# A change to a kernel

A Trainium2 kernel in raw Bass. Each change is traced through the code before it is run; then its result is given, and at the end why.

## The inputs

From the reference program:

~~~python
kernel_name = 'mk_sandwich_d2_jaxref_r4_6c1d9b'
~~~

The reference program's inputs, by name, type and shape:

~~~text
L0_attn_x: float32 [4, 1024, 256]
L0_attn_qkv_w: float32 [768, 256]
L0_attn_qkv_b: float32 [768]
L0_attn_out_w: float32 [256, 256]
L0_attn_out_b: float32 [256]
L0_ffn_W1: float32 [1024, 256]
L0_ffn_b1: float32 [1024]
L0_ffn_W2: float32 [256, 1024]
L0_ffn_b2: float32 [256]
L1_attn_Wq: float32 [1024, 256]
L1_attn_Wk: float32 [1024, 256]
L1_attn_Wv: float32 [1024, 256]
L1_attn_Wo: float32 [256, 1024]
L1_attn_Wg: float32 [1024, 256]
L1_attn_Wog: float32 [1024, 256]
L1_attn_Wd: float32 [16, 256]
L1_attn_bd: float32 [16]
L1_attn_norm_w: float32 [1024]
L1_ffn_gate_W: float32 [256, 8]
L1_ffn_W1: float32 [8, 256, 128]
L1_ffn_b1: float32 [8, 128]
L1_ffn_W2: float32 [8, 128, 256]
L1_ffn_b2: float32 [8, 256]
L1_ffn_Ws1: float32 [256, 128]
L1_ffn_bs1: float32 [128]
L1_ffn_Ws2: float32 [128, 256]
L1_ffn_bs2: float32 [256]
L1_ffn_route_scale: float32 []
~~~

## The kernel

This version passes the check below. Parts that the changes do not touch are left out, as marked.

~~~python
from contextlib import ExitStack
import numpy as np
import concourse.bass as bass
from concourse import mybir
F32 = mybir.dt.float32
F32R = mybir.dt.float32r
BF16 = mybir.dt.bfloat16
ALU = mybir.AluOpType
ACT = mybir.ActivationFunctionType
AX = mybir.AxisListType
P = 128
BATCH, SEQ, D = 4, 1024, 256
# ... lines 13 to 18 left out
AH, AD = 16, 16
# ... lines 20 to 34 left out
HID = GH * GD
J = HID // P
# ... lines 37 to 66 left out
def first(i, n):
    return isinstance(i, int) and i < n
def wait_past(eng, sem, value):
    if not isinstance(value, int) or value > 0:
        eng.wait_ge(sem, value)
def tokens(x):
    return x.rearrange("(i n p) c -> i p n c", p=P, n=NT)
def row(x):
    return x.rearrange("(a c) -> a c", a=1).to_broadcast([P, x.shape[0]])
# ... lines 76 to 85 left out
def normalize_with(nc, dve, x, xn, mv, rs, rs_ready, rs_count, xn_ready):
    dve.wait_ge(rs_ready, rs_count)
    for n in range(NT):
        nc.vector.tensor_scalar(xn[:, n, :], x[:, n, :], mv[:, n, 0:1], rs[:, 1, n:n + 1],
                                ALU.subtract, ALU.mult).then_inc(xn_ready, 1)
# ... lines 91 to 120 left out
    def sem(self, name):
        self.taken.append(self.nc.alloc_semaphore(f"{self.name}_{name}"))
        return self.taken[-1]
    def sems(self, name, n):
        return [self.sem(f"{name}{k}") for k in range(n)]
def phase_qkv(nc, x, w_t, bias, bias_cols, ident_d, parts, stacks):
    with ExitStack() as ctx:
# ... lines 128 to 180 left out
        def _(dve):
# ... lines 182 to 187 left out
            def normalize_x(i, u):
                if not first(i, 1):
                    dve.wait_ge(turned, KD * i)
                normalize_with(nc, dve, xin[:, u, :, :], xn, mv, rs, rs_ready, i + 1, xn_ready)
            def take_turned(i, u):
                for k in range(KD):
                    dve.wait_ge(xhi_ready, KD * i + k + 1)
                    nc.vector.tensor_tensor(xlo[:, u, k, :], psT[:, k, :], xhi[:, u, k, :],
                                            ALU.subtract).then_inc(xlo_ready, 1)
            def low_part(i, u, mt):
                dve.wait_ge(hi_ready, 4 * i + mt + 1)
                nc.vector.scalar_tensor_tensor(part[:, u, mt, 1, :], psQ[:, mt, :], b_in[:, mt:mt + 1],
                                               part[:, u, mt, 0, :], ALU.add, ALU.subtract).then_inc(lo_ready, 1)
            def take_values(i, u, pair):
                dve.wait_ge(v_done, 2 * i + pair + 1)
                ns = slice(2 * pair, 2 * pair + 2)
                nc.vector.tensor_tensor(va[:, NT * i + 2 * pair:NT * i + 2 * pair + 2, :, 1:VC],
                                        psV[:, ns, :].rearrange("p n (h d) -> p n h d", d=AD),
                                        b_v[:, :].rearrange("p (n h d) -> p n h d", n=1, d=AD).to_broadcast([P, 2, AH, AD]),
# ... lines 207 to 210 left out
            nc.vector.tensor_tensor(wlo[:, :, :], w[:, :, :], whi[:, :, :], ALU.subtract).then_inc(wlo_ready, 1)
            take_turned(0, 0)
            dve.wait_ge(b_ready, 32)
            def body(i, u, last):
# ... lines 215 to 224 left out
                if first(i, 1):
# ... lines 226 to 230 left out
        def _(pe):
            def turn_in(i):
                pe.wait_ge(xn_ready, NT * (i + 1))
                if not first(i, 1):
# ... lines 235 to 240 left out
            def body(i, u, last):
                pe.wait_ge(xlo_ready, KD * (i + 1))
                for mt in range(4):
                    if not first(i, 1):
# ... lines 245 to 252 left out
                for n in range(NT):
                    if n % 2 == 0 and not first(i, 1):
# ... lines 255 to 263 left out
        def _(act):
            def take_turned(i, u):
                for k in range(KD):
                    act.wait_ge(turned, KD * i + k + 1)
                    nc.scalar.copy(xhi[:, u, k, :], psT[:, k, :]).then_inc(xhi_ready, 1)
            act.wait_ge(w_in, 16 * KD)
            nc.scalar.copy(whi[:, :, :], w[:, :, :]).then_inc(whi_ready, 1)
            take_turned(0, 0)
            act.wait_ge(b_ready, 32)
            def body(i, u, last):
                for mt in range(4):
                    act.wait_ge(qk_done, 4 * i + mt + 1)
                    if mt == 0 and not first(i, 2):
# ... lines 277 to 283 left out
        def _(pool):
            minus_half(nc, pool, half, half_set)
            inverse_root(nc, pool, rs, half, ln_step, LN, rs_ready)
            def body(i, u, last):
                if not last:
                    inverse_root(nc, pool, rs, half, ln_step, LN * (i + 2), rs_ready)
                if first(i, 1):
# ... lines 291 to 345 left out
class Ffn:
    def __init__(self, nc, m, stacks, pt_at, beside_at, ident, psM, psSO):
# ... lines 348 to 361 left out
        self.wo, self.b_o, self.b_y = part.sb("wo", [P, KD, D]), part.sb("b_o", [P, D]), part.sb("b_y", [P, D])
# ... lines 363 to 402 left out
def phase_attention_ffn_gla(nc, stacks, dens, att_t, x, wo_t, bo, w1_t, b1_cols, w2_t, b2, ident_d, x_out, gla_arrays):
    with ExitStack() as ctx:
# ... lines 405 to 454 left out
        def _(sp):
# ... lines 456 to 463 left out
            def sums(u, w):
# ... lines 465 to 469 left out
                sp.dma_start(rb[:, w, :], dens[w].rearrange("(j a c) -> j a c", j=HG, a=1).to_broadcast([HG, VW, ST])
# ... lines 471 to 486 left out
            def ffn_loads(u):
# ... lines 488 to 492 left out
                if at == 2:
                    sp.dma_start(f_.wo[:, :, :], wo_t.rearrange("(k p) o -> p k o", p=P)).then_inc(f_.first_in, 16)
# ... lines 495 to 508 left out
            def body(b, g, last):
                for qh in range(QH):
                    u = unit(b, g, qh)
                    start = first(u, 1)
# ... lines 513 to 521 left out
                    if not (last and qh == 1):
                        rows(*unit_after(b, g, qh), None if first(u, 2) else u - 2)
                    else:
                        sp.wait_ge(on_ready, u - 1)
                    if not first(u, 2):
# ... lines 527 to 560 left out
        def _(dve):
# ... lines 562 to 580 left out
            def limits():
                dve.wait_ge(f_.summed, 1)
                nc.vector.tensor_scalar(f_.limit[:, 0, :], f_.psT[:, 0, 0:2], 1.0 / (FF * D), 1e-8, ALU.mult,
                                        ALU.max).then_inc(f_.limits, 1)
                dve.wait_ge(f_.limits, 1)
                nc.vector.tensor_scalar(f_.limit[:, 0, :], f_.limit[:, 0, :], 0.5, None, ALU.mult).then_inc(f_.limits, 1)
                dve.wait_ge(f_.limits, 2)
                nc.vector.tensor_scalar(f_.limit[:, 1, :], f_.limit[:, 0, :], -1.0, None, ALU.mult).then_inc(f_.limits, 1)
# ... lines 589 to 594 left out
            def ternary(n, w, tern):
                dve.wait_ge(f_.limits, 4 + n)
                nc.vector.scalar_tensor_tensor(tern[:, :, :].rearrange("p k o -> p (k o)"), w[:, :], f_.limit[:, 0, n:n + 1],
                                               f_.wx[:, :], ALU.is_gt, ALU.subtract).then_inc(f_.w_ready, 1)
# ... lines 599 to 609 left out
            def shift_xin(i):
                dve.wait_ge(f_.shift1_ready, i + 1)
                dve.wait_ge(f_.x_in, 16 * (i + 1))
                for n in range(NT):
                    nc.vector.tensor_scalar(f_.xin[:, n, :], f_.xin[:, n, :], -1.0, f_.shift1[:, n:n + 1], ALU.mult,
                                            ALU.add).then_inc(f_.xin_shifted, 1)
            def add_projected(i):
                dve.wait_ge(f_.rs1_ready, i + 1)
                for n in range(NT):
# ... lines 619 to 621 left out
                    nc.vector.scalar_tensor_tensor(f_.x1[:, i % 4, n, :], f_.a[:, n, :], f_.rs1[:, 1, n:n + 1], f_.xin[:, n, :],
                                                   ALU.mult, ALU.subtract).then_inc(f_.x1_ready, 1)
# ... lines 624 to 632 left out
            def take_turned(i):
                for k in range(KD):
# ... lines 635 to 637 left out
                    nc.vector.tensor_tensor(f_.xlo[:, i % 2, k, :], f_.psT[:, k, :], f_.xhi[:, i % 2, k, :],
                                            ALU.subtract).then_inc(f_.xlo_ready, 1)
# ... lines 640 to 644 left out
            def split_hidden(i, f):
# ... lines 646 to 648 left out
                nc.vector.tensor_tensor(f_.hlo[i % 2][:, f, :], f_.h[:, f % 4, :], f_.hhi[i % 2][:, f, :],
                                        ALU.subtract).then_inc(f_.hlo_even, 1)
            def take_y(i, pair):
# ... lines 652 to 655 left out
                nc.vector.tensor_tensor(f_.y[:, tiles, :], f_.psY[:, tiles, :],
                                        f_.b_y[:, :].rearrange("p (n c) -> p n c", n=1).to_broadcast([P, 2, D]),
# ... lines 658 to 663 left out
            def add_y(i):
                dve.wait_ge(f_.rs3_ready, i + 1)
                for n in range(NT):
# ... lines 667 to 669 left out
                    nc.vector.scalar_tensor_tensor(f_.xo[:, i % 2, n, :], f_.y[:, n, :], f_.rs3[:, 1, n:n + 1],
                                                   f_.x1[:, i % 4, n, :], ALU.mult, ALU.subtract).then_inc(f_.xo_ready, 1)
# ... lines 672 to 773 left out
        def _(pe):
# ... lines 775 to 815 left out
            def project(i, tiles=range(NT)):
# ... lines 817 to 820 left out
                for n in tiles:
                    for k in range(KD):
                        mm = pe.matmul(f_.psA[:, n, :], f_.aT[:, i % 2, k, n * P:(n + 1) * P], f_.wo[:, k, :],
# ... lines 824 to 958 left out
        def _(act):
            def copy_rows(u, slot):
                act.wait_ge(rows_turned, u + 1)
                wait_past(act, rows_in, 32 * u)
                nc.scalar.copy(mrow[:, :], psS[0:2 * TILES, slot, 0:P]).then_inc(rows_ready, 1)
            def copy_outputs(u, w):
# ... lines 965 to 967 left out
                nc.scalar.copy(osb[:, w, :], psO[:, :]).then_inc(osb_ready, 1)
            def exponentials(u, s, i, turning):
# ... lines 970 to 973 left out
                nc.scalar.activation(pt[:, s % (LAG + 2), ORDER[i], :], psS[:, (pos + 1) % 3, :], ACT.Exp,
                                     scale=AD ** -0.5).then_inc(ring_taken, 1)
            def shift_xin(i):
                act.wait_ge(f_.shift1_ready, i + 1)
                act.wait_ge(f_.x_in, 16 * (i + 1))
                for n in range(NT):
                    nc.scalar.activation(f_.xin[:, n, :], f_.xin[:, n, :], ACT.Identity, scale=-1.0,
                                         bias=f_.shift1[:, n:n + 1]).then_inc(f_.xin_shifted, 1)
            def shift_x1(i):
                act.wait_ge(f_.shift3_ready, i + 1)
                for n in range(NT):
                    nc.scalar.activation(f_.x1[:, i % 4, n, :], f_.x1[:, i % 4, n, :], ACT.Identity, scale=-1.0,
                                         bias=f_.shift3[:, n:n + 1]).then_inc(f_.x1_shifted, 1)
            def take_turned(i):
                for k in range(KD):
# ... lines 989 to 991 left out
                    nc.scalar.copy(f_.xhi[:, i % 2, k, :], f_.psT[:, k, :]).then_inc(f_.xhi_ready, 1)
# ... lines 993 to 1041 left out
        def _(pool):
# ... lines 1043 to 1048 left out
            def split_maxima(b, g, qh):
# ... lines 1050 to 1054 left out
                nc.gpsimd.tensor_tensor(mparts[:, 1, :], mx[:, qh, :], mparts[:, 0, :], ALU.subtract).then_inc(split, 1)
            def normalize(b, g, qh):
                u, w = unit(b, g, qh), qh
                pool.wait_ge(rb_in[w], 16 * (NG * b + g + 1))
                if not first(u, 2):
                    pool.wait_ge(on_out[w], 16 * (NG * b + g))
                nc.gpsimd.tensor_tensor(on[:, w, :], osb[:, w, :], rb[:, w, :], ALU.mult).then_inc(on_ready, 1)
            def roots(rs, stats, i, ready):
                inverse_root(nc, pool, rs, f_.half, stats, LN * (i + 1), ready)
            def shift(mv, rs, out, i, ready, shift_ready):
                pool.wait_ge(ready, i + 1)
                nc.gpsimd.tensor_tensor(out[:, :], mv[:, :, 0], rs[:, 1, :], ALU.mult).then_inc(shift_ready, 1)
# ... lines 1067 to 1076 left out
            def split_hidden(i, f):
# ... lines 1078 to 1080 left out
                nc.gpsimd.tensor_tensor(f_.hlo[i % 2][:, f, :], f_.h[:, f % 4, :], f_.hhi[i % 2][:, f, :],
                                        ALU.subtract).then_inc(f_.hlo_odd, 1)
# ... lines 1083 to 1119 left out
def phase_experts(nc, x, gate_w, w1, b1_cols, w2, b2, ws1, bs1_col, ws2, bs2, route_scale, ident_d, gate_rows, x_out):
# ... lines 1121 to 1123 left out
    with ExitStack() as ctx:
# ... lines 1125 to 1172 left out
        def _(sp):
# ... lines 1174 to 1194 left out
            sp.dma_start(r_scale[:, :], route_scale.to_broadcast([P, 1])).then_inc(const_in, 16)
# ... lines 1196 to 1217 left out
        def _(dve):
# ... lines 1219 to 1229 left out
            def wide(a):
                return a[:, :].rearrange("p (n e) -> p n e", e=1).to_broadcast([P, NT, NE])
            def choose(best, sel):
# ... lines 1233 to 1236 left out
                nc.vector.tensor_tensor(pick[:, :, :], pick[:, :, :], order[:, :, :], ALU.mult).then_inc(route, r.inc())
# ... lines 1238 to 1242 left out
            def route_tokens(i):
                r.start(i)
                dve.wait_ge(sig_ready, i + 1)
                nc.vector.tensor_scalar(score[:, :, :], sig[:, :, :], r_scale[:, 0:1], None,
                                        ALU.mult).then_inc(route, r.inc())
# ... lines 1248 to 1251 left out
                nc.vector.tensor_tensor(gates[:, :, :], score[:, :, :], sel1[:, :, :], ALU.mult).then_inc(route, r.inc())
                dve.wait_ge(route, r.now())
                nc.vector.scalar_tensor_tensor(score[:, :, :], sel1[:, :, :], -BIG, score[:, :, :], ALU.mult,
# ... lines 1255 to 1257 left out
                nc.vector.tensor_tensor(sel2[:, :, :], score[:, :, :], sel2[:, :, :], ALU.mult).then_inc(route, r.inc())
# ... lines 1259 to 1263 left out
                nc.vector.tensor_tensor(gates[:, :, :], gates[:, :, :], wide(best1), ALU.mult).then_inc(route, r.inc())
# ... lines 1265 to 1269 left out
                nc.vector.tensor_tensor(gparts[:, :, G_LO:G_LO + NE], gates[:, :, :], gparts[:, :, G_HI:G_HI + NE],
                                        ALU.subtract).then_inc(gates_ready, 1)
                r.end()
            def take_turned(i):
                for k in range(KD):
# ... lines 1275 to 1277 left out
                    nc.vector.tensor_tensor(xlo[:, i % 2, k, :], psX[k][:, :], xhi[:, i % 2, k, :], ALU.subtract).then_inc(xlo_ready, 1)
            def gate(i, k):
# ... lines 1280 to 1283 left out
                nc.vector.tensor_tensor(h[:, c % 4, :], h[:, c % 4, :], gb[:, i % 2, expert(k), :], ALU.mult).then_inc(gated, 1)
            def take_y(i):
# ... lines 1286 to 1288 left out
                for pair in range(2):
                    tiles = slice(2 * pair, 2 * pair + 2)
                    nc.vector.tensor_tensor(y[:, tiles, :], psY[:, i % 2, tiles, :],
                                            b_s[:, :].rearrange("p (n c) -> p n c", n=1).to_broadcast([P, 2, D]),
# ... lines 1293 to 1298 left out
            def add_y(i):
                dve.wait_ge(rs2_ready, i + 1)
                for n in range(NT):
# ... lines 1302 to 1304 left out
                    nc.vector.scalar_tensor_tensor(xo[:, i % 2, n, :], y[:, n, :], rs2[:, 1, n:n + 1], xin[:, i % 4, n, :],
                                                   ALU.mult, ALU.subtract).then_inc(xo_ready, 1)
            def low(n, w, hi, lo):
# ... lines 1308 to 1310 left out
                nc.vector.tensor_tensor(lo[everything].rearrange(shape), w[everything].rearrange(shape),
                                        hi[everything].rearrange(shape), ALU.subtract).then_inc(w_lo_ready, 1)
# ... lines 1313 to 1325 left out
            nc.vector.tensor_tensor(b_parts[G_HI2:GP, :], b_e[G_HI2:GP, :], b_parts[G_HI2:GP, :],
                                    ALU.subtract).then_inc(b_ready, 1)
# ... lines 1328 to 1437 left out
        def _(act):
            def take_turned(i):
                for k in range(KD):
# ... lines 1441 to 1443 left out
                    nc.scalar.copy(xT[:, k, :], psX[k][:, :])
                    if k == 0 and i > 1:
                        act.wait_ge(h_done, E * (i - 1))
                    nc.scalar.copy(xhi[:, i % 2, k, :], psX[k][:, :]).then_inc(xT_ready, 1)
# ... lines 1448 to 1453 left out
            def take_gates(i):
# ... lines 1455 to 1458 left out
                nc.scalar.copy(gTp[:, i % 2, :], psG[0:GP, :])
                nc.scalar.copy(gT[:, i % 2, :], psG[G_ALL:G_ALL + NE, :]).then_inc(gT_ready, 1)
# ... lines 1461 to 1471 left out
            def high(c):
# ... lines 1473 to 1476 left out
                nc.scalar.copy(hhi[:, c % 4, :], h[:, c % 4, :]).then_inc(hhi_ready, 1)
            def shift_x(i):
                act.wait_ge(shift_ready, i + 1)
                for n in range(NT):
                    nc.scalar.activation(xin[:, i % 4, n, :], xin[:, i % 4, n, :], ACT.Identity, scale=-1.0,
                                         bias=shift[:, n:n + 1]).then_inc(shifted, 1)
            def high_weights(n, w, hi):
                act.wait_ge(w_in[n], 48 if n == 0 else 32)
                everything = (slice(None),) * len(w.shape)
                nc.scalar.copy(hi[everything], w[everything]).then_inc(w_hi_ready, 1)
# ... lines 1487 to 1490 left out
            nc.scalar.copy(b_parts[:, :], b_e[:, :]).then_inc(b_hi, 1)
# ... lines 1492 to 1515 left out
        def _(pool):
            def low(c):
# ... lines 1518 to 1520 left out
                nc.gpsimd.tensor_tensor(hlo[:, c % 4, :], h[:, c % 4, :], hhi[:, c % 4, :], ALU.subtract).then_inc(hlo_ready, 1)
            def norm_of_x(i):
                inverse_root(nc, pool, rs, half, stats, LN * (i + 1), rs_ready)
            def norm_of_y(i):
# ... lines 1525 to 1528 left out
                nc.gpsimd.tensor_tensor(shift[:, :], mv2[:, :, 0], rs2[:, 1, :], ALU.mult).then_inc(shift_ready, 1)
# ... lines 1530 to 1542 left out
HEADS = 96 + GH
# ... lines 1544 to 1552 left out
def gla_programs(nc, m, f_, stacks, pt_at, beside_at, psM, psSO, x, wq_t, wk_t, wv_t, wg_t, wog_t, wo_t, wd_t, bd,
# ... lines 1554 to 1569 left out
        hi = hi_area.sb(name + "_hi", [P, KD, HID], F32R)
        raw_at = Area(nc, lo_area.name, lo_area.at, lo_area.end)
        return (hi, lo_area.sb(name + "_lo", [P, KD, HID], F32R)), raw_at.sb(name, [P, KD, HID])
    wg, wg_raw = weight("wg", early_v, early_o)
    wk, wk_raw = weight("wk", wx, early_b)
    wv, wv_raw = weight("wv", hidden_q, hidden_x)
    wq, wq_raw = weight("wq", second_late, second_late)
    wog, wog_raw = weight("wog", second_late, second_late)
    weights, raws = (wg, wk, wv, wq, wog), (wg_raw, wk_raw, wv_raw, wq_raw, wog_raw)
    xin = early_k.sb("xin", [P, NT, D])
    xhi = early_o.sb("xhi0", [P, KD, ST], F32R), last_x.sb("xhi1", [P, KD, ST], F32R)
    xlo = early_b.sb("xlo0", [P, KD, ST], F32R), last_x.sb("xlo1", [P, KD, ST], F32R)
    masked, wd = early_v.sb("masked", [P, P]), early_v.sb("wd", [P, KD, GH])
    neg_g, to_end = early_v.sb("neg_g", [P, 2, NC, GH]), early_v.sb("to_end", [P, 2, NC, GH])
    osum, chunk_sum = early_v.sb("osum", [P, P]), early_v.sb("chunk_sum", [HEADS, NC, 1])
    b_d, norm_w, ones = early_v.sb("b_d", [HEADS, 1]), early_v.sb("norm_w", [P, J]), early_v.sb("ones", [P, 1])
    st, mv, rs = early_v.sb("st", [P, NT, 6]), early_v.sb("mv", [P, NT, 2]), early_v.sb("rs", [P, 2, NT])
    st2, mv2, rs2 = early_v.sb("st2", [P, NT, 6]), early_v.sb("mv2", [P, NT, 2]), early_v.sb("rs2", [P, 2, NT])
    rs3 = early_v.sb("rs3", [P, 2, 1])
    half, half_set, ident = early_v.sb("half", [P, NT]), m.sem("half_set"), f_.ident
    wd_parts, sg = projected_a.sb("wd_parts", [P, 2, KD, P], F32R), projected_b.sb("sg", [P, 2, ST])
    rows, z, state = projected_c.sb("rows", [HEADS, NC, P]), projected_c.sb("z", [HEADS, NC, P]), projected_c.sb("state", [P, J, GD])
    kg = projected_c.sb("kg", [P, 2, HID])
    eg = residuals.sb("eg0", [P, J, P]), residuals.sb("eg1", [P, J, P])
    parts_at = Area(nc, "gla" + "u", residuals.at, residuals.end)
    osq, yT = residuals.sb("osq", [P, J, P]), residuals.sb("yT", [P, J, P])
    y_hi, y_lo = parts_at.sb("y_hi", [P, J, P], F32R), parts_at.sb("y_lo", [P, J, P], F32R)
    dm = last_q.sb("dm0", [P, GH, P]), last_q.sb("dm1", [P, GH, P])
    kT, qe = hidden_k.sb("kT", [P, J, P]), hidden_k.sb("qe", [P, J, P])
    v = hidden_w.sb("v", [P, 2, HID])
    freed_b, freed_s = area("v", stacks.part_at + 26 * kb, 2 * kb), area("t", beside_at + 16 * kb, 2 * kb)
    wo_at = Area(nc, "glawo", last_w.at, last_w.end)
    wo, wo_lo = last_w.sb("wo", [P, J, D]), wo_at.sb("lo", [P, J, D], F32R)
    wo_hi = [a.sb(f"wo_hi{j}", [P, D], F32R) for j, a in enumerate((
        projected_c, projected_c, freed_b, freed_b, freed_s, freed_s, early_o, early_v))]
    q, og = last_v.sb("q", [P, J, HALF]), last_v.sb("og", [P, J, HALF])
    y = last_y.sb("y", [P, NT, D])
    psP = psM[:, 0, :].rearrange("p (b t) -> p b t", b=2)
    psX = psM[:, 1, 0:ST].rearrange("p (j t) -> p j t", t=P)
    psW = psM[:, 1, ST:2 * ST]
    psA = psSO[:, 0:2, :].rearrange("p b (j t) -> p b j t", t=P)
    psO = psSO[:, 2:4, :].rearrange("p b (j t) -> p b j t", t=P)
    psX_flat = psM[:, 1, 0:ST]
# ... lines 1613 to 1619 stand in the diff
    cols_done, neg_g_ready, to_end_ready = m.sem("cols_done"), m.sem("neg_g_ready"), m.sem("to_end_ready")
    summed, g_row_ready, e_row_ready, rows_out = (m.sem(s) for s in ("summed", "g_row_ready", "e_row_ready", "rows_out"))
    left_ready, bias_set, wd_clear = m.sem("left_ready"), m.sem("bias_set"), m.sem("wd_clear")
    dm_in, eg_in = m.sems("dm_in", 2), m.sems("eg_in", 2)
    masked_ready, dm_ready = m.sem("masked_ready"), m.sem("dm_ready")
    q_done, q_ready, og_done, og_ready = (m.sem(s) for s in ("q_done", "q_ready", "og_done", "og_ready"))
    g_done, sig_ready, k_done, kg_ready, v_done, v_ready = (
        m.sem(s) for s in ("g_done", "sig_ready", "k_done", "kg_ready", "v_done", "v_ready"))
    kt_done, kt_ready, kw_ready = m.sem("kt_done"), m.sem("kt_ready"), m.sem("kw_ready")
    qe_ready, a_done, ad_ready = m.sem("qe_ready"), m.sem("a_done"), m.sem("ad_ready")
    s_done, o_done, yT_ready, osq_ready, osum_ready = (
        m.sem(s) for s in ("s_done", "o_done", "yT_ready", "osq_ready", "osum_ready"))
    kv_done, decayed, state_ready, state_zero = (m.sem(s) for s in ("kv_done", "decayed", "state_ready", "state_zero"))
    yhi_ready, ylo_ready, wo_hi_ready, wo_ready = m.sem("yhi_ready"), m.sem("ylo_ready"), m.sem("wo_hi_ready"), m.sem("wo_ready")
    out_done, square_ready, rs3_ready, y_ready = (m.sem(s) for s in ("out_done", "square_ready", "rs3_ready", "y_ready"))
    xo_ready, x_outd = m.sem("xo_ready"), m.sem("x_out")
    xv, ov = tokens(x), tokens(x_out)
    N_CONST = 16 * (4 + 1 + 4)
    N_WOG = 16 * 4 * KD
    PAIRS = J // 2
    COLS = HEADS - 64
    PASSES = ((0, xhi), (0, xlo), (1, xhi))
    ROWS_OUT = 16 * 3
    wd_again = wd[:, :, :].rearrange("p k (a h) -> p k a h", a=1).to_broadcast([P, KD, P // 32, GH])
    def wd_heads(part):
        return wd_parts[:, part, :, :].rearrange("p k (r h) -> p k r h", h=32)[:, :, :, 0:GH]
    columns = psX_flat[:, 0:NC * COLS].rearrange("p (n c) -> p n c", c=COLS)
    def each_supertile(eng, body):
        for i in range(NST):
            body(i, i % 2, i == NST - 1)
    def after_slot(i, u, n):
        return (i, u, n + 1) if n < NC - 1 else (i + 1, 1 - u, 0)
    def sync(sp):
        def load_first():
            sp.wait_ge(f_.w_ready, 2)
            for n, d in enumerate((wg_t, wk_t)):
                sp.dma_start(raws[n][:, :, :], d.rearrange("(k p) o -> p k o", p=P)).then_inc(w_in[n], 16)
            sp.wait_ge(f_.x_outd[0], 16)
            sp.dma_start(xin[:, :, :], xv[0]).then_inc(x_in, 16)
            sp.dma_start(wd[:, :, :], wd_t.rearrange("(k p) o -> p k o", p=P)).then_inc(wd_in, 16)
            sp.wait_ge(bias_set, 1)
            for r in range(0, HEADS, 32):
                sp.dma_start(b_d[r:r + GH, :], bd.rearrange("(h a) -> h a", a=1)).then_inc(const_in, 16)
            sp.dma_start(masked[:, :], masked_d).then_inc(const_in, 16)
            for half_p in range(2):
                for odd in range(2):
                    sp.dma_start(norm_w[GD * half_p:GD * (half_p + 1), 4 * odd:4 * (odd + 1)],
                                 norm_cols[GD * odd:GD * (odd + 1), 4 * half_p:4 * (half_p + 1)]).then_inc(const_in, 16)
        def load_values():
# ... lines 1669 to 1672 left out
            for k in range(KD):
                for half_p in range(2):
                    for odd in range(2):
                        sp.dma_start(wog_raw[:, k].rearrange("p (m c) -> p m c", c=GD)[:, J * odd + half_p:J * (odd + 1):2],
# ... lines 1677 to 1680 left out
        def load_rest():
            sp.wait_ge(f_.y_done, 2 * NST)
            load_decays(0, 0, 0)
            for half_p in range(2):
                for odd in range(2):
                    sp.dma_start(wo[GD * half_p:GD * (half_p + 1), 4 * odd:4 * (odd + 1), :],
                                 wo_t.rearrange("(h j b c) o -> h b c j o", h=2, b=2, c=GD)[half_p, odd]).then_inc(wo_in, 16)
# ... lines 1688 to 1695 left out
        def load_decays(i, u, n):
            c = NC * i + n
            if n:
                wait_past(sp, o_done, 2 * (c - 1))
# ... lines 1700 to 1703 left out
            for odd in range(2):
                r = decay_exp[u, n, odd].rearrange("j t -> (j t)")
                sp.dma_start(eg[n % 2][GD * odd:GD * (odd + 1), :, :].rearrange("p j t -> p (j t)"),
                             r.rearrange("(a c) -> a c", a=1).to_broadcast([GD, J * P])).then_inc(eg_in[n % 2], 16)
# ... lines 1708 to 1734 left out
    def tensor(pe):
        def turn_in(i, k):
            if k == 0:
                pe.wait_ge(xn_ready, NT * (i + 1))
                wait_past(pe, kt_ready, 0 if first(i, 1) else 2 * (NC * (i - 1) + 2) + 2)
# ... lines 1740 to 1749 left out
        def gate(i, u, n, h):
# ... lines 1751 to 1753 left out
            elif n % 2:
                pe.wait_ge(og_ready, J * i + PAIRS * (n // 2) + 3)
            elif n or not first(i, 1):
                pe.wait_ge(v_ready, 2 * c - 1)
            project(0, wg, h, u, n, g_done)
        def key(i, u, n, h):
# ... lines 1760 to 1762 left out
            elif n % 2:
                pe.wait_ge(og_ready, J * i + PAIRS * (n // 2) + 4)
            elif n or not first(i, 1):
# ... lines 1766 to 1771 left out
        def out_project(c):
            pe.wait_ge(ylo_ready, c + 1)
            wait_past(pe, y_ready, c)
            if c == 0:
                pe.wait_ge(const_set, 1)
                pe.wait_ge(wo_ready, J)
            for j in range(J):
                pe.matmul(psW[:, 0:D], y_hi[:, j, :], wo_hi[j][:, :], start=(j == 0), stop=False)
                pe.matmul(psW[:, 0:D], y_lo[:, j, :], wo_hi[j][:, :], start=False, stop=False)
                pe.matmul(psW[:, 0:D], y_hi[:, j, :], wo_lo[:, j, :], start=False, stop=(j == J - 1))
            pe.matmul(psW[:, D:D + 1], osum[:, :], ones[:, :], start=True, stop=True).then_inc(out_done, 1)
# ... lines 1783 to 1789 left out
        def decay_columns(i):
            pe.wait_ge(left_ready, i + 1)
            if not first(i, 1):
# ... lines 1793 to 1812 left out
        def half_supertile(i, u, hf, c, turning):
            base = J * i + PAIRS * hf
# ... lines 1815 to 1841 left out
        def slot(i, u, n, last):
# ... lines 1843 to 1846 left out
            def scores(g):
                pe.wait_ge(kt_ready, 2 * c + g + 1)
                if g == 0 and n % 2 == 0:
                    pe.wait_ge(q_ready, J * i + PAIRS * (n // 2 + 1))
                wait_past(pe, ad_ready, 2 * (2 * c + g) if n or g or not first(i, 1) else 0)
# ... lines 1852 to 1857 left out
            def from_state():
# ... lines 1859 to 1863 left out
                wait_past(pe, osq_ready, 2 * c if n or not first(i, 1) else 0)
# ... lines 1865 to 1871 left out
            def from_chunk(odd):
# ... lines 1873 to 1880 left out
                mm.then_inc(o_done, 1)
# ... lines 1882 to 1922 left out
        def first_logits():
            pe.wait_ge(wd_ready, 1)
# ... lines 1925 to 1947 left out
    def scalar(act):
        def take_turned(i, u, k):
# ... lines 1950 to 1953 left out
            nc.scalar.copy(xhi[u][:, k, :], psX_flat).then_inc(xT_ready, 1)
        def sigmoid(i, n, h):
            c = NC * i + n
            act.wait_ge(g_done, 2 * c + h + 1)
            if n or not first(i, 1):
                act.wait_ge(kg_ready, 2 * c - 1 + h)
            nc.scalar.activation(sg[:, h, :], psP[:, 0, :], ACT.Tanh, scale=0.5).then_inc(sig_ready, 1)
        def take_values(i, n, h):
            c = NC * i + n
            act.wait_ge(v_done, 2 * c + h + 1)
            nc.scalar.copy(v[:, n % 2, h * ST:(h + 1) * ST], psP[:, h, :]).then_inc(v_ready, 1)
        def keys_taken(i, n, g):
            c = NC * i + n
            act.wait_ge(kt_done, 2 * c + g + 1)
            nc.scalar.copy(kT[:, 4 * g:4 * g + 4, :], psX[:, :, :]).then_inc(kt_ready, 1)
# ... lines 1969 to 1976 left out
        def softplus(i):
            act.wait_ge(z_ready, 2 * i + 2)
            nc.scalar.activation(rows[:, :, :], rows[:, :, :], ACT.Exp, scale=-1.0).then_inc(soft, 1)
            act.wait_ge(soft, 2 * i + 1)
            nc.scalar.activation(rows[:, :, :], rows[:, :, :], ACT.Ln, bias=1.0).then_inc(soft, 1)
        def take_columns(i, u):
            act.wait_ge(cols_done, i + 1)
            act.wait_ge(neg_g_ready, i + 1)
            if not first(i, 2):
                act.wait_ge(kw_ready, NC * (i - 1))
            nc.scalar.activation(to_end[:, u, :, :], columns[:, :, 32:COLS], ACT.Exp).then_inc(to_end_ready, 1)
        def take_rows(i):
            act.wait_ge(g_row_ready, i + 1)
            nc.scalar.activation(rows[32:32 + GH, :, :], rows[32:32 + GH, :, :], ACT.Exp).then_inc(e_row_ready, 1)
        def half_supertile(i, u, hf, turning):
            base = J * i + PAIRS * hf
            c = NC * i + 2 * hf
            wait_past(act, a_done, 2 * c if hf or not first(i, 1) else 0)
            wait_past(act, qe_ready, 2 * c if hf or not first(i, 1) else 0)
            for jp in range(PAIRS):
                act.wait_ge(q_done, base + jp + 1)
                nc.scalar.activation(q[:, 2 * jp:2 * jp + 2, :], psP[:, jp % 2, :].rearrange("p (j t) -> p j t", j=2),
                                     ACT.Copy, scale=0.5).then_inc(q_ready, 1)
                if jp % 2:
                    decay_exps(i, u, 2 * hf, jp // 2)
            wait_past(act, yT_ready, 2 * c if hf or not first(i, 1) else 0)
            for jp in range(PAIRS):
                act.wait_ge(og_done, base + jp + 1)
                nc.scalar.activation(og[:, 2 * jp:2 * jp + 2, :], psP[:, jp % 2, :].rearrange("p (j t) -> p j t", j=2),
                                     ACT.Tanh, scale=0.5).then_inc(og_ready, 1)
                if turning and jp % 2:
                    take_turned(i + 1, 1 - u, jp // 2)
        def slot(i, u, n, last):
            c = NC * i + n
            ahead = not (last and n == NC - 1)
            ni, nu, nn = after_slot(i, u, n)
            if ahead:
                sigmoid(ni, nn, 0)
                if n % 2 == 0:
                    decay_exps(ni, nu, nn, 0)
                if n == 2 and not last:
                    softplus(i + 1)
                if n == 3:
                    take_rows(ni)
                sigmoid(ni, nn, 1)
                if n == 3:
                    take_columns(ni, nu)
                keys_taken(ni, nn, 0)
# ... lines 2025 to 2035 stand in the diff
                high_out()
            if n % 2 and ahead:
                half_supertile(ni, nu, nn // 2, n == 1 and not last)
        def high(n, k):
# ... lines 2040 to 2048 stand in the diff
            nc.scalar.copy(wd_heads(0), wd_again).then_inc(wd_hi_ready, 1)
        def first_turned(k):
            take_turned(0, 0, k)
        def first_gates():
            softplus(0)
            sigmoid(0, 0, 0)
        def first_values():
            act.wait_ge(f_.hlo_even, FT // 2 * NST)
            act.wait_ge(f_.hlo_odd, FT // 2 * NST)
            for k in range(KD):
                high(2, k)
            take_rows(0)
            sigmoid(0, 0, 1)
            for k in range(KD):
                high(3, k)
            take_columns(0, 0)
        def first_queries():
            for g in range(2):
                take_values(0, 0, g)
                keys_taken(0, 0, g)
            for k in range(KD):
                high(4, k)
            half_supertile(0, 0, 0, False)
        def body(i, u, last):
            for n in range(NC):
                slot(i, u, n, last)
        def rest():
            each_supertile(act, body)
        return high, first_heads, first_turned, first_gates, first_values, first_queries, rest
    def vector(dve):
        s, s2 = Steps(LN), Steps(LN)
        def stats_of_x(i, u):
            s.start(i)
            dve.wait_ge(x_in, 16 * (i + 1))
            tile_stats(nc, dve, xin, st, mv, rs, stats, s)
            s.end()
        def normalize_x(i, u):
            normalize_with(nc, dve, xin, xin, mv, rs, rs_ready, i + 1, xn_ready)
        def take_turned(i, u, k):
            dve.wait_ge(xT_ready, KD * i + k + 1)
            nc.vector.tensor_tensor(xlo[u][:, k, :], psX_flat, xhi[u][:, k, :], ALU.subtract).then_inc(xlo_ready, 1)
        def gated_keys(i, n, h):
# ... lines 2091 to 2093 left out
            if h == 0 and not (first(i, 1) and n < 2):
                dve.wait_ge(kv_done, c - 1)
            nc.vector.scalar_tensor_tensor(kg[:, n % 2, h * ST:(h + 1) * ST], sg[:, h, :], 1.0, psP[:, 1, :],
                                           ALU.add, ALU.mult).then_inc(kg_ready, 1)
        def mean_square(c):
            dve.wait_ge(out_done, c + 1)
            nc.vector.tensor_scalar(rs3[:, 0, :], psW[:, D:D + 1], 1.0 / HID, RMS_EPS, ALU.mult,
                                    ALU.add).then_inc(square_ready, 1)
        def take_out(c, n, i_of_y):
            dve.wait_ge(rs3_ready, c + 1)
            if n == 0 and not first(i_of_y, 1):
                dve.wait_ge(x_outd, 16 * i_of_y)
            nc.vector.tensor_scalar(y[:, n, :], psW[:, 0:D], rs3[:, 1, :], None, ALU.mult).then_inc(y_ready, 1)
# ... lines 2107 to 2113 left out
        def decay_logits(i):
# ... lines 2115 to 2117 left out
            if not first(i, 1):
                dve.wait_ge(rows_out, ROWS_OUT * i)
                dve.wait_ge(cols_done, i)
            nc.vector.scalar_tensor_tensor(rows[:, :, :], z[:, :, :], -1.0, z[:, :, :], ALU.mult,
                                           ALU.max).then_inc(z_ready, 1)
        def decays(i):
            dve.wait_ge(soft, 2 * i + 2)
            dve.wait_ge(const_set, 1)
            nc.vector.scalar_tensor_tensor(z[:, :, :], z[:, :, :], 0.0, rows[:, :, :], ALU.max, ALU.add).then_inc(sp_ready, 1)
            dve.wait_ge(sp_ready, i + 1)
            for n in range(NC):
                done = nc.vector.tensor_tensor_scan(rows[:, n, :], ones[0:HEADS, :].to_broadcast([HEADS, P]), z[:, n, :],
                                                    0.0, ALU.mult, ALU.subtract)
# ... lines 2131 to 2134 left out
            nc.vector.tensor_tensor(rows[96:HEADS, :, :], chunk_sum[96:HEADS, :, :].to_broadcast([GH, NC, P]),
                                    rows[96:HEADS, :, :], ALU.subtract).then_inc(left_ready, 1)
        def take_columns(i, u):
            dve.wait_ge(cols_done, i + 1)
            if not first(i, 2):
                dve.wait_ge(dm_ready, 2 * NC * (i - 1))
            nc.vector.tensor_scalar(neg_g[:, u, :, :], columns[:, :, 0:GH], -1.0, None, ALU.mult).then_inc(neg_g_ready, 1)
        def queries_decayed(i, n, g):
            c = NC * i + n
            js = slice(4 * g, 4 * g + 4)
            if g == 0:
                dve.wait_ge(eg_in[n % 2], 32 * (2 * i + n // 2 + 1))
                wait_past(dve, s_done, c if n or not first(i, 1) else 0)
            dve.wait_ge(q_ready, J * i + PAIRS * (n // 2) + 2 * g + 2)
            nc.vector.tensor_tensor(qe[:, js, :], q[:, js, (n % 2) * P:(n % 2 + 1) * P], eg[n % 2][:, js, :],
                                    ALU.mult).then_inc(qe_ready, 1)
        def slot(i, u, n, last):
# ... lines 2152 to 2154 left out
            past = n or not first(i, 1)
            def weighted(g):
                dve.wait_ge(a_done, 2 * c + g + 1)
                dve.wait_ge(dm_ready, 2 * c + g + 1)
                for odd in range(2):
                    hs = slice(8 * g + odd, 8 * g + 8, 2)
                    nc.vector.tensor_tensor(dm[n % 2][:, hs, :], psA[:, odd, :, :], dm[n % 2][:, hs, :],
                                            ALU.mult).then_inc(ad_ready, 1)
# ... lines 2163 to 2166 left out
            def take_outputs(g):
                js = slice(4 * g, 4 * g + 4)
                dve.wait_ge(o_done, 2 * c + g + 1)
                if g == 0:
                    if n % 2 == 0:
                        dve.wait_ge(og_ready, J * i + PAIRS * (n // 2 + 1))
                    wait_past(dve, out_done, c if past else 0)
                nc.vector.scalar_tensor_tensor(yT[:, js, :], og[:, js, (n % 2) * P:(n % 2 + 1) * P], 1.0, psO[:, g, :, :],
                                               ALU.add, ALU.mult).then_inc(yT_ready, 1)
            if n % 2 == 0 and past:
                mean_square(c - 1)
            weighted(0)
            if n == 2 and not last:
                decay_logits(i + 1)
            if ahead:
                gated_keys(ni, nn, 0)
            if n % 2 == 0 and past:
                take_out(c - 1, (n - 1) % NC, i if n else i - 1)
            update()
            weighted(1)
            if n == 3 and not last:
                take_columns(i + 1, 1 - u)
            if n % 2:
                mean_square(c - 1)
            if n % 2 == 0:
                for g in range(2):
                    queries_decayed(ni, nn, g)
            if n == 0 and past:
                stats_of_y(i - 1)
            if n == 1 and not last:
                stats_of_x(i + 1, 1 - u)
            if ahead:
                gated_keys(ni, nn, 1)
            take_outputs(0)
            if n % 2:
                take_out(c - 1, n - 1, i)
            take_outputs(1)
            if n == 0 and past:
                normalize_y(i - 1)
            dve.wait_ge(osq_ready, 2 * c + 2)
            nc.vector.tensor_reduce(osum[:, :], osq[:, :, :].rearrange("p j t -> p t j"), AX.X,
                                    ALU.add).then_inc(osum_ready, 1)
            dve.wait_ge(osum_ready, c + 1)
            nc.vector.tensor_copy(y_hi[:, :, :], yT[:, :, :]).then_inc(yhi_ready, 1)
            dve.wait_ge(yhi_ready, c + 1)
            nc.vector.tensor_tensor(y_lo[:, :, :], yT[:, :, :], y_hi[:, :, :], ALU.subtract).then_inc(ylo_ready, 1)
# ... lines 2213 to 2219 stand in the diff
                decays(i + 1)
            if n % 2 and ahead:
                for g in range(2):
                    queries_decayed(ni, nn, g)
            if n == 1 and not last:
                for k in range(KD):
                    take_turned(i + 1, 1 - u, k)
        def low(n, k):
            dve.wait_ge(w_hi_ready, KD * n + k + 1)
            nc.vector.tensor_tensor(weights[n][1][:, k, :], raws[n][:, k, :], weights[n][0][:, k, :],
                                    ALU.subtract).then_inc(w_lo_ready, 1)
        def set_constants():
            nc.vector.memset(b_d[:, :], 0.0).then_inc(bias_set, 1)
            nc.vector.memset(ones[:, :], 1.0).then_inc(const_set, 1)
        def first_stats():
            stats_of_x(0, 0)
        def first_norm():
            normalize_x(0, 0)
        def clear_heads():
            nc.vector.memset(wd_parts[:, :, :, :].bitcast(F32), 0.0).then_inc(wd_clear, 1)
        def low_heads():
            dve.wait_ge(wd_hi_ready, 1)
            nc.vector.tensor_tensor(wd_heads(1), wd_again, wd_heads(0), ALU.subtract).then_inc(wd_ready, 1)
        def first_turned(k):
            take_turned(0, 0, k)
        def first_keys():
            dve.wait_ge(const_in, N_CONST)
            decay_logits(0)
            gated_keys(0, 0, 0)
        def first_decays():
            decays(0)
            for k in range(KD):
                low(2, k)
        def first_columns():
            gated_keys(0, 0, 1)
            take_columns(0, 0)
            for k in range(KD):
                low(3, k)
        def first_queries():
            for k in range(KD):
                low(4, k)
            for g in range(2):
                queries_decayed(0, 0, g)
# ... lines 2263 to 2273 left out
    def gpsimd(pool):
# ... lines 2275 to 2281 left out
        def mask(i, n, g):
# ... lines 2283 to 2285 left out
            nc.gpsimd.tensor_tensor(dm[n % 2][:, hs, :], dm[n % 2][:, hs, :],
                                    masked[:, :].rearrange("p (h t) -> p h t", h=1).to_broadcast([P, 8, P]),
                                    ALU.add).then_inc(masked_ready, 1)
        def weigh_keys(i, u, n):
            c = NC * i + n
            pool.wait_ge(kt_done, 2 * c + 2)
            pool.wait_ge(to_end_ready, i + 1)
            nc.gpsimd.tensor_tensor(kg[:, n % 2, :].rearrange("p (h d) -> p h d", d=GD),
                                    kg[:, n % 2, :].rearrange("p (h d) -> p h d", d=GD),
                                    to_end[:, u, n, :].rearrange("p (h d) -> p h d", d=1).to_broadcast([P, GH, GD]),
                                    ALU.mult).then_inc(kw_ready, 1)
        def clear_state(i):
            wait_past(pool, state_ready, 0 if first(i, 1) else NC * i)
            nc.gpsimd.memset(state[:, :, :], 0.0).then_inc(state_zero, 2)
        def slot(i, u, n, last):
            c = NC * i + n
            ahead = not (last and n == NC - 1)
            ni, nu, nn = after_slot(i, u, n)
            if n % 2 == 0:
                for g in range(2):
                    mask(ni, nn, g)
            pool.wait_ge(s_done, c + 1)
            pool.wait_ge(eg_in[n % 2], 32 * (2 * i + n // 2 + 1))
            nc.gpsimd.tensor_tensor(state[:, :, :], state[:, :, :], eg[n % 2][:, :, P - 1:P].to_broadcast([P, J, GD]),
                                    ALU.mult).then_inc(decayed, 1)
            if n or not first(i, 1):
                root_square(c - 1)
            if n == 0 and not first(i, 1):
                inverse_root(nc, pool, rs2, half, stats2, LN * i, rs2_ready)
            if n == 1 and not last:
                inverse_root(nc, pool, rs, half, stats, LN * (i + 2), rs_ready)
            if n % 2 and ahead:
                for g in range(2):
                    mask(ni, nn, g)
            if n == 0 and not first(i, 1):
                residual(i - 1, 1 - u)
            if ahead:
                weigh_keys(ni, nu, nn)
            if n == NC - 1 and u == 1 and not last:
                clear_state(i + 1)
        def first_root():
            minus_half(nc, pool, half, half_set)
            inverse_root(nc, pool, rs, half, stats, LN, rs_ready)
        def first_state():
# ... lines 2330 to 2344 stand in the diff
        def rest():
            each_supertile(pool, body)
            root_square(NC * NST - 1)
            inverse_root(nc, pool, rs2, half, stats2, LN * NST, rs2_ready)
            residual(NST - 1, 1)
        return first_root, first_state, first_masks, rest
    return GlaPrograms(sync, tensor, scalar, vector, gpsimd)
def sandwich(nc, x, qkv_w_t, qkv_b, qkv_b_cols, out_w_t, out_b, ffn_w1_t, ffn_b1_cols, ffn_w2_t, ffn_b2,
             wq_t, wk_t, wv_t, wo_t, wg_t, wog_t, wd_t, bd, norm_cols,
             gate_w, moe_w1, moe_b1_cols, moe_w2, moe_b2, ws1, bs1_col, ws2, bs2, route_scale,
             ident, masked, out):
    def scratch(name, shape, dt=F32):
        return nc.dram_tensor(name, shape, dt, kind="Internal").ap()
    parts = scratch("qk_parts", [2, NST, NG, HG * AD, 2, ST])
    dens, att_t = scratch("sums", [QH, HG * ST]), scratch("attended", [NST, NG * P, ST])
    x2, x3 = (scratch(f"stream{k}", [TOKENS, D]) for k in (2, 3))
    decay_rows, decay_exp = scratch("decay_rows", [2, NC, GH, P]), scratch("decay_exp", [2, NC, 2, J, P])
    gate_rows = scratch("gate_rows", [2, NE, ST])
    with ExitStack() as ctx:
        stacks = Stacks(Place(nc, ctx, "stack"), parts)
        phase_qkv(nc, x, qkv_w_t, qkv_b, qkv_b_cols, ident, parts, stacks)
        gla_arrays = {"wq_t": wq_t, "wk_t": wk_t, "wv_t": wv_t, "wg_t": wg_t, "wog_t": wog_t, "wo_t": wo_t, "wd_t": wd_t,
                      "bd": bd, "norm_cols": norm_cols, "masked_d": masked, "decay_rows": decay_rows,
                      "decay_exp": decay_exp, "x_out": x3}
        phase_attention_ffn_gla(nc, stacks, dens, att_t, x, out_w_t, out_b, ffn_w1_t, ffn_b1_cols, ffn_w2_t, ffn_b2, ident,
                                x2, gla_arrays)
    phase_experts(nc, x3, gate_w, moe_w1, moe_b1_cols, moe_w2, moe_b2, ws1, bs1_col, ws2, bs2, route_scale,
                  ident, gate_rows, out)
def kernel(**inputs):
    import concourse.bacc as bacc
    from concourse.bass_utils import run_bass_kernel_spmd
    a = {name: np.asarray(v) for name, v in inputs.items()}
    l0a, l0f, l1a, l1f = "L0_attn_", "L0_ffn_", "L1_attn_", "L1_ffn_"
    def columns(v):
        return v.reshape(-1, P).T
    def heads_in_turn(v):
        qk = v[:2 * D].reshape(2, NG, HG, AD, *v.shape[1:]).swapaxes(2, 3).reshape(2 * D, *v.shape[1:])
        return np.concatenate([qk, v[2 * D:]])
    laid_out = {
        "x": a[l0a + "x"].reshape(TOKENS, D),
        "qkv_w_t": heads_in_turn(a[l0a + "qkv_w"]).T,
        "qkv_b": a[l0a + "qkv_b"],
        "qkv_b_cols": columns(heads_in_turn(a[l0a + "qkv_b"])),
# ... lines 2388 to 2395 left out
        "norm_cols": columns(a[l1a + "norm_w"]),
# ... lines 2397 to 2419 left out
~~~

## The check

Each version is built for the chip and then run in the instruction-level simulator with its race detector on. The run must end, and the outputs must be finite and agree with the reference within bounds. A version can fail by a data race, a semaphore race, a deadlock, NaN or inf, wrong values, a read of memory that it has not written, or a refusal by the build. The simulator fills memory that was never written with NaN and refuses most reads of bytes that still belong to an earlier tile.

## Change 1, to the kernel above

~~~diff
--- before.py
+++ after.py
@@ -1613,7 +1613,7 @@
     psX_kv = psX_flat.rearrange("p (j d) -> p j d", d=GD)
     const_in, wd_in, wo_in, x_in, x_again = m.sem("const_in"), m.sem("wd_in"), m.sem("wo_in"), m.sem("x_in"), m.sem("x_again")
     w_in, w_hi_ready, w_lo_ready, xlo_ready = m.sems("w_in", 5), m.sem("w_hi_ready"), m.sem("w_lo_ready"), m.sem("xlo_ready")
-    const_set, wo_scaled, wd_hi_ready, wd_ready = m.sem("const_set"), m.sem("wo_scaled"), m.sem("wd_hi"), m.sem("wd_ready")
+    const_set, norm_halved, wd_hi_ready, wd_ready = m.sem("const_set"), m.sem("norm_halved"), m.sem("wd_hi"), m.sem("wd_ready")
     stats, rs_ready, xn_ready, turned, xT_ready = (m.sem(s) for s in ("stats", "rs_ready", "xn_ready", "turned", "xT_ready"))
     stats2, rs2_ready, yn_ready = m.sem("stats2"), m.sem("rs2_ready"), m.sem("yn_ready")
     z_done, z_ready, soft, sp_ready = m.sem("z_done"), m.sem("z_ready"), m.sem("soft"), m.sem("sp_ready")
@@ -2025,11 +2025,11 @@
                 if n % 2 == 0:
                     decay_exps(ni, nu, nn, 1)
                 keys_taken(ni, nn, 1)
+            wait_past(act, out_done, c if n or not first(i, 1) else 0)
             for g in range(2):
-                act.wait_ge(yT_ready, 2 * c + g + 1)
-                if g == 0:
-                    wait_past(act, out_done, c if n or not first(i, 1) else 0)
+                act.wait_ge(o_done, 2 * c + g + 1)
                 nc.scalar.activation(osq[:, 4 * g:4 * g + 4, :], psO[:, g, :, :], ACT.Square).then_inc(osq_ready, 1)
+            for g in range(2):
                 if ahead:
                     take_values(ni, nn, g)
             if c == 0:
@@ -2040,9 +2040,10 @@
             act.wait_ge(w_in[n], N_WOG if n == 4 else 16)
             nc.scalar.copy(weights[n][0][:, k, :], raws[n][:, k, :]).then_inc(w_hi_ready, 1)
         def high_out():
-            act.wait_ge(wo_scaled, 2)
+            act.wait_ge(wo_in, 16 * 4)
+            act.wait_ge(norm_halved, 1)
             for j in range(J):
-                nc.scalar.copy(wo_hi[j][:, :], wo[:, j, :]).then_inc(wo_hi_ready, 1)
+                nc.scalar.activation(wo_hi[j][:, :], wo[:, j, :], ACT.Copy, scale=norm_w[:, j:j + 1]).then_inc(wo_hi_ready, 1)
         def first_heads():
             act.wait_ge(wd_in, 16)
             act.wait_ge(wd_clear, 1)
@@ -2213,7 +2214,8 @@
             if c == 0:
                 for j in range(J):
                     dve.wait_ge(wo_hi_ready, j + 1)
-                    nc.vector.tensor_tensor(wo_lo[:, j, :], wo[:, j, :], wo_hi[j][:, :], ALU.subtract).then_inc(wo_ready, 1)
+                    nc.vector.scalar_tensor_tensor(wo_lo[:, j, :], wo[:, j, :], norm_w[:, j:j + 1], wo_hi[j][:, :], ALU.mult,
+                                                   ALU.subtract).then_inc(wo_ready, 1)
             if n == 1 and not last:
                 normalize_x(i + 1, 1 - u)
             if n == 2 and not last:
@@ -2330,15 +2332,10 @@
             clear_state(0)
         def first_masks():
             pool.wait_ge(const_in, N_CONST)
+            nc.gpsimd.tensor_scalar(norm_w[:, :], norm_w[:, :], 0.5, None, ALU.mult).then_inc(norm_halved, 1)
             for g in range(2):
                 mask(0, 0, g)
             weigh_keys(0, 0, 0)
-            pool.wait_ge(wo_in, 16 * 4)
-            nc.gpsimd.tensor_tensor(wo[:, :, :], wo[:, :, :],
-                                    norm_w[:, :].rearrange("p (j c) -> p j c", c=1).to_broadcast([P, J, D]),
-                                    ALU.mult).then_inc(wo_scaled, 1)
-            pool.wait_ge(wo_scaled, 1)
-            nc.gpsimd.tensor_scalar(wo[:, :, :], wo[:, :, :], 0.5, None, ALU.mult).then_inc(wo_scaled, 1)
         def body(i, u, last):
             for n in range(NC):
                 slot(i, u, n, last)
~~~

### Trace

1. The diff, hunk by hunk.
 - Semaphore `wo_scaled` becomes `norm_halved`; the count of semaphores is unchanged.
 - ScalarE `slot`: the `out_done` wait moves ahead of the g loop. The wait on `yT_ready, 2 * c + g + 1` becomes `o_done, 2 * c + g + 1` before the Square of `psO[:, g]` into `osq`. `take_values` moves to its own loop.
 - `high_out` waits on `wo_in` 64 and `norm_halved` 1, and scales `wo[:, j]` by `norm_w[:, j:j+1]` into `wo_hi[j]`.
 - VectorE `wo_lo` becomes `wo * norm_w - wo_hi` in one instruction.
 - Pool halves `norm_w` in place in `first_masks`; its two passes over `wo`, with waits `wo_in` 64 and `wo_scaled` 1, are gone.

2. Does `norm_w` hold valid data before each read? `first_masks` begins `pool.wait_ge(const_in, N_CONST)` with N_CONST = 16 * 9 = 144: four `b_d` loads, one `masked`, four `norm_w` loads, each adding 16. Full count means all landed. The Pool multiply then increments `norm_halved` to 1, and ScalarE waits for 1. VectorE has no direct wait, but `dve.wait_ge(wo_hi_ready, j + 1)` follows an ACT instruction that itself followed `norm_halved` and `wo_in`. The chain closes both.

3. Are the operands legal? `norm_w` is [P, J], so `norm_w[:, j:j+1]` is a [P, 1] fp32 pointer scalar, which ScalarE takes as scale and VectorE as scalar. All are in SBUF, starting at partition 0. Pool's `tensor_scalar` is SBUF to SBUF, with an immediate. ACT.Copy with a scale is already used for `q`, though there with an immediate.

4. Are the values the same? Previously hi = round(wo * norm * 0.5) and lo = that product less hi. Now the scale is norm * 0.5, and halving is exact in fp32 barring underflow, so both forms give the same product up to rounding. `wo_lo` comes from `wo_at`, made at `last_w.at` before `wo` is allocated, so it overlays `wo`. At trip j = 0 the instruction reads `wo[:, 0, :]` and writes the same bytes, after `wo_hi[0]` was made. At j = 7 it is the same. The old subtraction had the same one-to-one overlay, and ACT has finished with slice j by `wo_hi_ready` j + 1.

5. Does removing the Pool passes free anything too early? The removed waits were `wo_in` 64, now on ScalarE, and `wo_scaled` 1, internal. `high_out` is still issued after the c = 0 squares. The old completion of `weigh_keys(0, 0, 0)` ahead of `high_out` no longer comes through `wo_scaled`; it reads `kg` and `to_end`, and the `wo_hi` tiles in `projected_c`, `freed_b`, `freed_s`, `early_o` and `early_v` are allocated beside these, not over them, as far as the printed areas show.

6. Can the hoisted waits form a cycle? For c = 0, `wait_past(act, out_done, 0)` emits nothing. For c = 1, ACT waits `out_done` 1, which comes from `out_project(0)`, needing `ylo_ready` 1, `wo_ready` 8 and `const_set`. VectorE produces these in its slot 0, after `osq_ready` 2 and `wo_hi_ready` 8, both produced by ACT in its slot 0. No cycle shows. Moving `take_values` after both squares delays `v_ready`. The squares need `o_done` 2c + 2, so a cycle would require PE to wait on the next slot's `v_ready` before issuing `from_chunk(c)`. The PE order in `slot` is left out. The old loop already demanded `yT_ready` 2c + 1, hence `o_done` 2c + 1, before the first value copy; the second output is the only addition.

7. Is `osq` safe to overwrite? `y_hi` overlays `osq`, because `parts_at` starts at `residuals.at` taken before `osq`. PE reads `y_hi` of chunk c - 1 until `out_done` c, and the hoisted wait is exactly that. VectorE writes `y_hi` only after `osum_ready` c + 1, which follows `osq_ready` 2c + 2. This closes.

8. Who reads `psO[:, g]`, and when? `psO = psSO[:, 2:4, :]`, one 2 KiB bank for each g (4 * 128 fp32 = 512). VectorE `take_outputs(g)` waits `dve.wait_ge(o_done, 2 * c + g + 1)` and reads `psO[:, g, :, :]` into `yT`. ScalarE now waits for that same count and reads the same bank. At c = 0, g = 0 both start on `o_done` 1. At c = 5, g = 1 both wait for 12. No increment of either is awaited by the other: `osq_ready` is awaited by VectorE only after both `take_outputs`, and `yT_ready` is no longer awaited here by ACT. The c-1 `yT_ready` waits in `half_supertile` concern an earlier chunk. The Trainium skill's PSUM page states that ScalarE and VectorE accesses to one bank and quadrant collide, reads against reads included. All 128 partitions are used, so all four quadrants meet. The removed wait was what separated them, and the kernel orders another such pair: ACT `take_columns` waits `neg_g_ready`, VectorE's read of `columns`.

9. Does PE still know that `psO` has been drained? `from_state` prints `wait_past(pe, osq_ready, 2 * c ...)`. Before, `osq_ready` 2c implied `yT_ready` 2c, so both readers were done. Now it implies only ACT's reads. For c = 1, `osq_ready` 2 may be met while VectorE is still in, or before, `take_outputs(1)` of c = 0. VectorE's `update()`, `weighted` and `queries_decayed` for the next slot all precede `take_outputs`, so waits on them would not protect it. Lines 1859 to 1863 are partly left out and could hold a `yT_ready` wait, so this second hazard is not certain. Step 8 does not depend on it.

10. Weighing. The weight-scaling half closes by `norm_halved` and `wo_hi_ready`. The moved Square leaves ScalarE and VectorE reading one PSUM bank with nothing between them, from the first chunk on, and probably also leaves PE free to overwrite bank data that VectorE has yet to read. The forecast is a data race, reported as a bank conflict or as PE's write against VectorE's read. The remaining chance of a pass rests on a detector that ignores paired reads together with an unseen PE wait.

Verdict before the run: it fails with a data race (chance of passing: 14 in 100).

### Result

The version failed with a data race.

~~~text
PsumBankConflict: PSUM bank conflict (core 0): Activation READ(att_ps_psSO) and the earlier DVE READ(att_ps_psSO) both use PSUM bank 6, partitions 0-31, and nothing orders them: the earlier instruction is DVE instruction #1229 and engine Activation is only synchronized with DVE instructions through #1228.
Prior Instruction I-4203 : DVE TensorScalarPtr wait:S[gla_og_ready]>=4 out=[dt.float32@glai_sb_yT_1206_set:[[1024, 128], [1, 512]]] in=[dt.float32@glap_sb_og_1225_set:[[2048, 128], [256, 4], [1, 128]], 1, dt.float32@att_ps_psSO_set+1024:[[2048, 128], [1, 512]]] op0=AluOpType.add reverse0=False op1=AluOpType.mult reverse1=False apply_transpose=False is_tensor_scalar_addr=False is_scalar_tensor_tensor=True is_tensor_tensor_scan=False negate_second_output=False  update:S[gla_yT_ready]++1
Current Instruction I-22953 : ACT Activation wait:S[gla_o_done]>=1 out=[dt.float32@glai_sb_osq_1205_set:[[1024, 128], [1, 512]]] in=[dt.float32@att_ps_psSO_set+1024:[[2048, 128], [1, 512]], 0, 1, 0] func=ActivationFunctionType.Square  update:S[gla_osq_ready]++1
~~~

## Trying a fix

Step 8 found this: Activation's Square, released by `gla_o_done` at 1, meets the DVE read with `gla_yT_ready` as its update, instruction #1229, in PSUM bank 6, partitions 0-31. Restoring only that wait orders both and also restores what `osq_ready` promises PE in step 9.

~~~diff
--- before.py
+++ after.py
@@ -2028,5 +2028,5 @@
             wait_past(act, out_done, c if n or not first(i, 1) else 0)
             for g in range(2):
-                act.wait_ge(o_done, 2 * c + g + 1)
+                act.wait_ge(yT_ready, 2 * c + g + 1)
                 nc.scalar.activation(osq[:, 4 * g:4 * g + 4, :], psO[:, g, :, :], ACT.Square).then_inc(osq_ready, 1)
             for g in range(2):
~~~

Each Square again follows the VectorE read of its bank, and `osq_ready` 2c again implies that both readers have finished. `take_outputs` waits for no `osq_ready` of its own chunk, so the printed waits form no cycle. The remaining risks are the value copies, still behind both squares while the PE order is partly left out, and the new weight scaling, whose waits the first failure may have kept from being reached. Neither looks likely to fail. Chance of passing: 85 in 100.

The patched version passed the check.

The run confirms that waiting for `yT_ready` removes the conflict and that no second fault shows in the simulator; the patched version was not run on a chip. The patch cures the fault. It gives up the Square's start on `o_done`, and keeps the hoisted `out_done` wait, the separate value copies and the weight scaling. Step 9's hazard was not tested alone.

## Why change 1 failed

Two engines on one PSUM bank and quadrant must be ordered, reads against reads included; the message enforces this and the Trainium skill's PSUM page states it. Before the change, `act.wait_ge(yT_ready, 2 * c + g + 1)` held the Square back until VectorE's read had completed.

A chip would be exposed as well (not run): by that page, overlapping reads raise `PSUM_COLLISION`, status 1004, and colliding readers mostly get wrong data.

The trace in hindsight. Step 8 decided it. Sentences of steps 9 and 6 are false or too wide. Step 9's order of `queries_decayed` holds for even `n`, such as c = 0; for odd `n` the next slot's `queries_decayed` come after `take_outputs`, so a PE wait on them would protect `psO` there. The `weighted` calls that precede `take_outputs` in a slot are that slot's own; the next slot's `weighted` always come after it, so a PE wait on those before its write would protect `psO` too. Step 6 lists `const_set` among the products of slot 0, but `set_constants` makes it. Neither changes the verdict.

Step 9's second hazard, PE overwriting `psO` before VectorE has read it, was not reported by the run and rests partly on left-out lines of `from_state`. The patched version does not have it: there `osq_ready` 2c again implies `yT_ready` 2c. Step 5's claim that the `wo_hi` tiles lie beside `kg` and `to_end`, and step 6's absence of a cycle, also leaned on unseen lines. The patched version keeps both arrangements and passes, so neither gives a fault in the simulator; that says nothing more about the unseen lines. Step 10's doubt whether paired reads are checked is settled: they are.

To carry over. When a wait on another engine's result is replaced by a wait on the common producer, check whether the old wait also kept two engines off the same PSUM bank and quadrant, even if both only read. Check too whether a later writer relied on one reader's count to cover both.
